# A change to a kernel

A Trainium2 kernel in raw Bass. Each change is traced through the code before it is run; then its result is given, and at the end why.

## The inputs

From the reference program:

~~~python
kernel_name = 'mk_sandwich_d1_jaxref_r4_190b6e'
_drawn_inputs = setup_inputs
def setup_inputs(seed: int=0):
    np.random.seed(seed)
    _w = jnp.asarray
    def _L0_attn_setup():
        import jax, jax.numpy as jnp
        import numpy as np
        H = 16
        def rotate_half(x):
            x1 = x[..., ::2]
            x2 = x[..., 1::2]
            return jnp.concatenate((-x2, x1), axis=-1)
        def rope_cache(n, hd):
            freqs = 10000.0 ** (-jnp.arange(0, hd, 2, dtype=jnp.float32) / hd)
            angles = jnp.arange(n, dtype=jnp.float32)[:, None] * freqs
            sin = jnp.sin(angles)
            cos = jnp.cos(angles)
            sin = jnp.stack([sin, sin], axis=-1).reshape(n, hd)
            cos = jnp.stack([cos, cos], axis=-1).reshape(n, hd)
            return (sin, cos)
        key = jax.random.key(seed)
        k1, k2, k3 = jax.random.split(key, 3)
        dim, inner = (256, 256)
        x = jax.random.normal(k1, (2, 512, dim), dtype=jnp.float32)
        w_qkv = jax.random.normal(k2, (dim, 3 * inner), dtype=jnp.float32) * dim ** (-0.5)
        w_out = jax.random.normal(k3, (inner, dim), dtype=jnp.float32) * inner ** (-0.5)
        b_out = jnp.zeros((dim,), dtype=jnp.float32)
        return {'x': x, 'w_qkv': w_qkv, 'w_out': w_out, 'b_out': b_out}
    _L0_attn_in = _L0_attn_setup()
    def _L0_ffn_setup():
        import jax, jax.numpy as jnp
        import numpy as np
        TOP_K = 2
        key = jax.random.key(seed)
        ks = jax.random.split(key, 7)
        B, L, D, H, E, S = (2, 512, 256, 128, 16, 512)
        s = lambda fan_in: (1.0 / np.sqrt(fan_in)).astype(np.float32)
        return {'x': jax.random.normal(ks[0], (B, L, D), jnp.float32), 'gate_w': jax.random.normal(ks[1], (E, D), jnp.float32) * s(D), 'w1': jax.random.normal(ks[2], (E, H, D), jnp.float32) * s(D), 'w2': jax.random.normal(ks[3], (E, D, H), jnp.float32) * s(H), 'sfc1': jax.random.normal(ks[4], (S, D), jnp.float32) * s(D), 'sfc2': jax.random.normal(ks[5], (S, D), jnp.float32) * s(D), 'sfc3': jax.random.normal(ks[6], (D, S), jnp.float32) * s(S)}
    _L0_ffn_in = _L0_ffn_setup()
    _d = {'L0_attn_x': _L0_attn_in['x'], 'L0_attn_w_qkv': _L0_attn_in['w_qkv'], 'L0_attn_w_out': _L0_attn_in['w_out'], 'L0_attn_b_out': _L0_attn_in['b_out'], 'L0_ffn_gate_w': _L0_ffn_in['gate_w'], 'L0_ffn_w1': _L0_ffn_in['w1'], 'L0_ffn_w2': _L0_ffn_in['w2'], 'L0_ffn_sfc1': _L0_ffn_in['sfc1'], 'L0_ffn_sfc2': _L0_ffn_in['sfc2'], 'L0_ffn_sfc3': _L0_ffn_in['sfc3']}
    _x0 = _d['L0_attn_x']
    _d['L0_attn_x'] = jax.random.normal(jax.random.fold_in(jax.random.key(seed), 1), (8, 512, 256), dtype=_x0.dtype)
    del _x0
    return _d
def setup_inputs(seed=0):
    import zlib
    import numpy as np
    out = dict(_drawn_inputs(seed))
    spreads = {'L0_attn_b_out': (0.0, 0.1)}
    factors = {}
    for name, (base, spread) in spreads.items():
        noise = np.random.default_rng([zlib.crc32(name.encode()), seed]).standard_normal(out[name].shape)
        drawn = base * np.exp(spread * noise) if base else spread * noise
        out[name] = jnp.asarray(drawn.astype(out[name].dtype))
    for name, factor in factors.items():
        out[name] = (out[name] * factor).astype(out[name].dtype)
    return out
~~~

## The kernel

This version passes the check below. Parts that the changes do not touch are left out, as marked.

~~~python
import concourse.bass as bass
from concourse import mybir
from contextlib import ExitStack
B, N, D, H, HD = 8, 512, 256, 16, 16
P = 128
QT = N // P
DC = D // P
GH = 4
NG = H // GH
EPS = 1e-5
F32 = mybir.dt.float32
F32R = mybir.dt.float32r
ALU = mybir.AluOpType
ACT = mybir.ActivationFunctionType
AX = mybir.AxisListType
def later(count):
    return not isinstance(count, int) or count > 0
def attention(nc, ctx, x_in, w_qkv, cos_in, sin_in, ident_in, rows_in, X, O, ident, ident_r):
    def sb(name, shape, dt=F32):
        return ctx.enter_context(nc.sbuf_tensor(name, shape, dt))
    def ps(name):
        return ctx.enter_context(nc.psum_tensor(name, [P, 512], F32))
    def sem(name):
        return ctx.enter_context(nc.semaphore(name))
    w_raw = sb("w_raw", [P, DC, 3 * D])
    w_hi = sb("w_hi", [P, DC, 3 * D], F32R)
    w_lo = sb("w_lo", [P, DC, 3 * D], F32R)
# ... lines 28 to 49 left out
    o_t = sb("o_t", [P, N])
    rden = sb("rden", [P, QT * GH])
# ... lines 52 to 102 left out
    A_JOBS = [("xt", 0), ("xt", 1), ("qk", 0), ("qk", 1), ("qk", 2), ("v", 0), ("qk", 3), ("v", 1)]
# ... lines 104 to 115 left out
    def staging(odd, g, p, kind):
        c0 = (kind == "k") * D + (g * GH + 2 * p) * HD
        src = qk[odd][:, :, c0:c0 + 2 * HD].rearrange("p t (a j) -> p t a j", a=2)
# ... lines 119 to 129 left out
    def sync_engine(sp):
        sp.dma_start(X[:, 0:QT, :], x_v[:, 0:QT, :]).then_inc(x_first, 16)
# ... lines 132 to 135 left out
        for b in range(1, B):
            sp.dma_start(X[:, b * QT:(b + 1) * QT, :], x_v[:, b * QT:(b + 1) * QT, :]).then_inc(x_rest, 16)
# ... lines 138 to 142 left out
    def gpsimd_engine(pool):
# ... lines 144 to 163 left out
        def rope(b, odd, t):
# ... lines 165 to 172 left out
            nc.gpsimd.tensor_tensor(heads(rope_a[:, :]), src, c, ALU.mult).then_inc(rope_part, 1)
            nc.gpsimd.tensor_tensor(heads(rope_b[:, :])[:, :, 0:8], src[:, :, 1::2],
                                    s_[:, 0:8].unsqueeze(1).broadcast_to([P, 2 * H, 8]), ALU.mult).then_inc(rope_part, 1)
            nc.gpsimd.tensor_tensor(heads(rope_b[:, :])[:, :, 8:16], src[:, :, 0::2],
                                    s_[:, 8:16].unsqueeze(1).broadcast_to([P, 2 * H, 8]), ALU.mult).then_inc(rope_part, 1)
            pool.wait_ge(rope_part, n * 3 + 3)
            nc.gpsimd.tensor_tensor(qk[odd][:, t, :], rope_a[:, :], rope_b[:, :], ALU.add).then_inc(qk_done, 1)
# ... lines 180 to 191 left out
    def scalar_engine(act):
        def evacuate_t(G, gp, p, kind, half):
            if kind == "q":
# ... lines 195 to 197 left out
                nc.scalar.copy(q_st[gp][p][:, :], bank_t[:, :]).then_inc(q_done, 1)
            else:
                act.wait_ge(tr_ps, G * 4 + 2 * p + 2)
                rows = slice(64 * half, 64 * half + 64)
                nc.scalar.copy(k_st[gp][p][half][rows, :], bank_t[rows, :]).then_inc(k_done, 1)
        def a_job(b, odd, what, n):
            if what == "xt":
# ... lines 205 to 207 left out
                nc.scalar.copy(xt_hi[:, n, :], bank_a[:, :]).then_inc(xth_done, 1)
            if what == "qk":
# ... lines 210 to 212 left out
                nc.scalar.copy(qk_raw[n % 2][:, :], bank_a[:, :]).then_inc(qk_out, 1)
            if what == "v":
# ... lines 215 to 217 left out
                nc.scalar.copy(v_aug[odd][:, 2 * n:2 * n + 2, :, 0:HD].rearrange("p t h d -> p (t h) d"),
                               bank_a[:, :].rearrange("p (h d) -> p h d", d=HD)).then_inc(v_done, 1)
        def max_job(G, gp, p):
            act.wait_ge(mt_ps, G * 2 + p + 1)
            nc.scalar.copy(q_st[gp][p][:, :], bank_o[:, :]).then_inc(mt_done, 1)
        def out_job(G):
# ... lines 224 to 226 left out
            nc.scalar.copy(o_t[:, :], av[:, :]).then_inc(ot_done, 1)
        act.wait_ge(tables, 48)
        nc.scalar.copy(ident_r[:, :], ident[:, :]).then_inc(w_hi_done, 1)
        act.wait_ge(w_loaded, 16)
        nc.scalar.copy(w_hi[:, :, :], w_raw[:, :, :]).then_inc(w_hi_done, 1)
# ... lines 232 to 266 left out
    def vector_engine(dve):
        def norm_stats(b, t):
            dve.sem_inc(held[0], 1)
            nc.vector.bn_stats(stats[:, t, :], X[:, bass.ds(b * QT + t, 1), :].rearrange("p a d -> p (a d)")).then_inc(stats_done, 1)
# ... lines 271 to 277 left out
        def norm_apply(b, t):
# ... lines 279 to 282 left out
            nc.vector.tensor_scalar(xn[:, t, :], X[:, bass.ds(b * QT + t, 1), :].rearrange("p a d -> p (a d)"),
                                    meanvar[:, t, 0:1], rstd[:, t:t + 1],
                                    ALU.subtract, ALU.mult).then_inc(xn_done, 1)
        def xt_low(b, c):
            dve.wait_ge(xth_done, b * DC + c + 1)
            nc.vector.tensor_tensor(xt_lo[:, c, :], bank_a[:, :], xt_hi[:, c, :].bitcast(F32),
                                    ALU.subtract).then_inc(xtl_done, 1)
        def row_max(G, i, t):
# ... lines 291 to 294 left out
            nc.vector.tensor_reduce(negmax[i // 2][:, t, i % 2:i % 2 + 1], natural[t % 2][:, :], AX.X, ALU.max,
                                    negate=True).then_inc(max_done, 1)
        def max_split(G, gp, p):
# ... lines 298 to 301 left out
            nc.vector.tensor_tensor(place(49, F32R), negmax[p][:, :, :], place(48, F32), ALU.subtract).then_inc(nm_done, 1)
        def stage(b, odd, g, p, kind):
# ... lines 304 to 317 left out
            nc.vector.tensor_tensor(columns(buf, lo, HD, F32R), src, columns(buf, his[0], HD, F32), ALU.subtract).then_inc(staged, 1)
        def normalise(b, g):
# ... lines 320 to 324 left out
            nc.vector.tensor_tensor(
                O[:, bass.ds(b * QT, QT), g * GH * HD:(g + 1) * GH * HD].rearrange("p t (i j) -> p t i j", i=GH),
                view[:, :, 0:HD].rearrange("p (t i) j -> p t i j", t=QT),
                rden[:, :].rearrange("p (t i) -> p t i", t=QT).unsqueeze(3).broadcast_to([P, QT, GH, HD]),
                ALU.mult).then_inc(on_done, 1)
# ... lines 330 to 339 left out
        nc.vector.tensor_tensor(w_lo[:, :, :], w_raw[:, :, :], w_hi[:, :, :].bitcast(F32),
                                ALU.subtract).then_inc(w_split, 1)
# ... lines 342 to 392 left out
    def tensor_engine(pe):
        def a_job(b, what, n):
            if what == "xt":
# ... lines 396 to 416 left out
            terms = [(k, t, c, x, w) for k, t in enumerate(tiles) for c in range(DC)
                     for x, w in ((xt_lo, w_hi), (xt_hi, w_lo), (xt_hi, w_hi))]
            for j, (k, t, c, x, w) in enumerate(terms):
                last = nc.tensor.matmul(bank_a[:, k * width:(k + 1) * width], x[:, c, t * P:(t + 1) * P], w[:, c, cols],
                                        start=j == 0, stop=j == len(terms) - 1, skip_group_check=True)
# ... lines 422 to 531 left out
NT = B * QT
E, HID = 16, 128
S = 512
SC = S // P
U32 = mybir.dt.uint32
TILES = 2 * NT + E
# ... lines 538 to 542 left out
    def step(self, instruction):
        self.n += 1
        instruction.then_inc(self.semaphore, 1)
        self.engine.wait_ge(self.semaphore, self.round * self.per + self.n)
# ... lines 547 to 550 left out
def run_block(nc, sync=None, gpsimd=None, scalar=None, vector=None, tensor=None):
    with nc.Block() as block:
        if sync:
            block.sync(sync)
        if gpsimd:
            block.gpsimd(gpsimd)
        if scalar:
            block.scalar(scalar)
        if vector:
            block.vector(vector)
        if tensor:
            block.tensor(tensor)
def tiles_of(T, b, n=QT):
    return T[:, bass.ds(b * QT, n), :]
def feed_forward(nc, ctx, w_out, b_out, gate_t, experts_t, iota_in, upper_in, steps_in, rows128_in, rows_in, rows_out, out, X, O, ident):
    def sb(name, shape, dt=F32):
        return ctx.enter_context(nc.sbuf_tensor(name, shape, dt))
    def sem(name):
        return ctx.enter_context(nc.semaphore(name))
    W1, W2 = 0, E * DC * HID
    S1 = W2 + E * D
# ... lines 572 to 579 stand in the diff
    ids = sb("ids", [P, NT, 2])
    wts = sb("wts", [P, NT, 2])
    owner_i = sb("owner_i", [1, 4 + TILES], mybir.dt.int32)
    slots_i = sb("slots_i", [P, NT, 2], U32)
    def three(out_ap, pieces, first=True, last=True):
        k = 0
        for st, mv in pieces:
            for a, b in ((st[1], mv[0]), (st[0], mv[1]), (st[0], mv[0])):
                ins = nc.tensor.matmul(out_ap, a, b, start=first and k == 0, stop=last and k == 3 * len(pieces) - 1)
                k += 1
        return ins
    def three_acc(out_ap, st, mv, start, stop):
        for k, (a, b) in enumerate(((st[1], mv[0]), (st[0], mv[1]), (st[0], mv[0]))):
# ... lines 593 to 599 stand in the diff
        return not isinstance(b, int) or 0 <= b < B
    def row_steps(engine, step):
        for s in range(4):
            step(s)
        with engine.Fori(4, B - 1) as s:
            step(s)
        for s in range(B - 1, B + 3):
            step(s)
    with ExitStack() as sub:
        psem = lambda name: sub.enter_context(nc.semaphore("p_" + name))
        sbt = lambda name, shape, dt=F32: sub.enter_context(nc.sbuf_tensor("p_" + name, shape, dt))
        bank = lambda name, shape: sub.enter_context(nc.psum_tensor("p_" + name, shape, F32))
        small_in, small_hi, small_lo, raw_in, raw_hi, raw_lo = (psem(x) for x in "small_in small_hi small_lo raw_in raw_hi raw_lo".split())
        flat_s, ta_s, ha_s, la_s, proj_s, bn1_s, ag1_s, var1_s, pow1_s, nmr1_s = (
            psem(x) for x in "flat ta ha la proj bn1 ag1 var1 pow1 nmr1".split())
        z_s, x1_s, bn2_s, ag2_s, var2_s, pow2_s, nmr2_s = (psem(x) for x in "z x1 bn2 ag2 var2 pow2 nmr2".split())
        x2_s, tc_s, keep_s, hc_s, lc_s, gate_s, lt_s, lg_s, chain_s, gap_s, ratio_s, route_s = (
            psem(x) for x in "x2 tc keep hc lc gate lt lg chain gap ratio route".split())
        halves_s = psem("halves")
        held = [psem(f"held{i}") for i in range(2)]
# ... lines 620 to 622 left out
        raw = sbt("raw", [P, CHUNK])
# ... lines 624 to 632 left out
        lt = sbt("lt", [E, N])
        logits = sbt("logits", [P, QT, E])
# ... lines 635 to 640 left out
        bank_y = [bank(f"y{c}", [P, 2, D]) for c in range(2)]
        bank_c = [bank(f"c{c}", [P, N]) for c in range(DC)]
        bank_g = bank("g", [P, N])
        bank_l = bank("l", [P, QT, E])
        small = lambda c0, n: (small_h[:, c0:c0 + n], small_l[:, c0:c0 + n])
        GW, BIAS = DC * D, DC * D + DC * P
        def sync(sp):
# ... lines 648 to 652 left out
            def step(s):
                if in_row(s):
                    if later(s):
                        sp.wait_ge(raw_lo, s)
                    sp.dma_start(raw[:, :], experts_t[:, bass.ds(s * CHUNK, CHUNK)]).then_inc(raw_in, 16)
            row_steps(sp, step)
        def gpsimd(pool):
            nc.gpsimd.memset(halves[:, :], -0.5).then_inc(halves_s, 1)
            pool.wait_ge(halves_s, 1)
            def step(s):
                if in_row(s - 1):
                    pool.wait_ge(var2_s, s)
                    if later(s - 1):
                        pool.wait_ge(nmr2_s, s - 1)
                        pool.wait_ge(x2_s, (s - 1) * QT)
                    nc.gpsimd.tensor_tensor(rstd[1][:, :], vareps[1][:, :], halves[:, :], ALU.pow).then_inc(pow2_s, 1)
                if in_row(s):
                    pool.wait_ge(var1_s, s + 1)
                    if later(s):
                        pool.wait_ge(z_s, s * QT)
                    nc.gpsimd.tensor_tensor(rstd[0][:, :], vareps[0][:, :], halves[:, :], ALU.pow).then_inc(pow1_s, 1)
                if in_row(s - 2):
                    pool.wait_ge(x2_s, (s - 1) * QT)
# ... lines 676 to 683 stand in the diff
                if later(b):
                    act.wait_ge(ta_s, b * DC)
                nc.scalar.copy(heads[:, :, :], tiles_of(O, b)).then_inc(flat_s, 1)
            def step(s):
                if in_row(s):
                    for c in range(DC):
                        act.wait_ge(ta_s, s * DC + c + 1)
                        if later(s):
                            act.wait_ge(proj_s, s * 2)
                        nc.scalar.copy(ta_hi[:, c, :], bank_a[c][:, :]).then_inc(ha_s, 1)
                b = s - 1
                if in_row(b):
                    act.wait_ge(nmr1_s, b + 1)
                    for t in range(QT):
                        nc.scalar.activation(one(O, b * QT + t), bank_y[t // 2][:, t % 2, :], ACT.Identity,
                                             bias=nmr[0][:, t:t + 1], scale=rstd[0][:, t:t + 1]).then_inc(z_s, 1)
                if in_row(s + 1):
                    copy_heads(s + 1)
                b = s - 2
                if in_row(b):
                    act.wait_ge(nmr2_s, b + 1)
                    if later(b):
                        act.wait_ge(tc_s, b * DC)
                        act.wait_ge(keep_s, b)
                    for t in range(QT):
                        nc.scalar.activation(x2[:, t, :], one(X, b * QT + t), ACT.Identity,
# ... lines 710 to 716 stand in the diff
                        if later(b):
                            act.wait_ge(gate_s, b)
                        nc.scalar.copy(tc_hi[:, c, :], bank_c[c][:, :]).then_inc(hc_s, 1)
                if in_row(s - 3):
                    act.wait_ge(gap_s, s - 2)
                    nc.scalar.activation(ratio[:, :], gap[:, :], ACT.Exp).then_inc(ratio_s, 1)
                if in_row(b):
                    act.wait_ge(gate_s, b + 1)
                    if later(b):
                        act.wait_ge(lg_s, b)
                    nc.scalar.copy(lt[:, :], bank_g[0:E, :]).then_inc(lt_s, 1)
            act.wait_ge(small_in, 80)
            nc.scalar.copy(small_h[:, :], small_raw[:, :]).then_inc(small_hi, 1)
            copy_heads(0)
            row_steps(act, step)
        def vector(dve):
            chain = Chain(dve, chain_s, 5)
# ... lines 734 to 744 left out
            def scale_of_mean(i):
                return nc.vector.scalar_tensor_tensor(nmr[i][:, :], meanvar[i][:, :, 0], -1.0, rstd[i][:, :], ALU.mult, ALU.mult)
            def step(s):
                if in_row(s):
                    for c in range(DC):
                        dve.wait_ge(ha_s, s * DC + c + 1)
                        nc.vector.tensor_tensor(ta_lo[:, c, :], bank_a[c][:, :], ta_hi[:, c, :].bitcast(F32), ALU.subtract).then_inc(la_s, 1)
                e = s - 3
                if in_row(e):
                    chain.start(e)
                    dve.wait_ge(lg_s, e + 1)
                    chain.step(nc.vector.tensor_copy(logits[:, :, :], bank_l[:, :, :]))
# ... lines 757 to 759 left out
                    chain.step(last)
                    nc.vector.tensor_tensor(gap[:, :], top[:, :, 1], top[:, :, 0], ALU.subtract).then_inc(gap_s, 1)
                    for t in range(QT):
                        last = nc.vector.max_index(topi[:, t, :], top[:, t, :], logits[:, t, :])
                    chain.step(last)
                    nc.vector.tensor_copy(ids[:, bass.ds(e * QT, QT), :], topi[:, :, 0:2])
                b = s - 1
                if in_row(b):
                    dve.wait_ge(z_s, b * QT + QT)
                    nc.vector.tensor_tensor(tiles_of(X, b), tiles_of(X, b), tiles_of(O, b), ALU.add).then_inc(x1_s, 1)
                    dve.wait_ge(x1_s, b + 1)
                    statistics(1, b, lambda t: one(X, b * QT + t), bn2_s, ag2_s, var2_s)
                if in_row(s):
                    dve.wait_ge(proj_s, s * 2 + 2)
                    statistics(0, s, lambda t: bank_y[t // 2][:, t % 2, :], bn1_s, ag1_s, var1_s)
                b = s - 2
                if in_row(b):
                    for c in range(DC):
                        dve.wait_ge(hc_s, b * DC + c + 1)
                        nc.vector.tensor_tensor(tc_lo[:, c, :], bank_c[c][:, :], tc_hi[:, c, :].bitcast(F32), ALU.subtract).then_inc(lc_s, 1)
# ... lines 780 to 789 left out
                if in_row(e):
                    dve.wait_ge(ratio_s, e + 1)
                    chain.step(nc.vector.tensor_scalar_add(den[:, :], ratio[:, :], 1.0))
                    chain.step(nc.vector.reciprocal(wts[:, bass.ds(e * QT, QT), 0], den[:, :]))
                    nc.vector.tensor_tensor(wts[:, bass.ds(e * QT, QT), 1], ratio[:, :], wts[:, bass.ds(e * QT, QT), 0], ALU.mult).then_inc(route_s, 1)
# ... lines 795 to 798 left out
            nc.vector.tensor_tensor(small_l[:, :], small_raw[:, :], small_h[:, :].bitcast(F32), ALU.subtract).then_inc(small_lo, 1)
            row_steps(dve, step)
        def tensor(pe):
# ... lines 802 to 811 left out
            def step(s):
                if in_row(s - 3):
                    pe.wait_ge(lt_s, s - 2)
                    if later(s - 3):
                        pe.wait_ge(route_s, s - 3)
                    pe.sem_inc(held[1], 1)
                    for t in range(QT):
                        last = nc.tensor.transpose(bank_l[:, t, :], lt[:, t * P:(t + 1) * P], ident[0:E, 0:E])
                    last.then_inc(lg_s, 1)
                if in_row(s):
                    pe.wait_ge(la_s, s * DC + DC)
                    if later(s):
                        pe.wait_ge(z_s, s * QT)
                    for k in range(2):
                        for t in (2 * k, 2 * k + 1):
                            cols = slice(t * P, (t + 1) * P)
                            for bias_part in (small_l, small_h):
                                nc.tensor.matmul(bank_y[k][:, t % 2, :], first_row[:, :], bias_part[:, BIAS:BIAS + D],
                                                 start=t % 2 == 0 and bias_part is small_l, stop=False, skip_group_check=True)
                            for c in range(DC):
                                last = three_acc(bank_y[k][:, t % 2, :], (ta_hi[:, c, cols], ta_lo[:, c, cols]), small(c * D, D),
                                                 False, t % 2 == 1 and c == DC - 1)
                        last.then_inc(proj_s, 1)
                if in_row(s + 1):
                    transpose_heads(s + 1)
                b = s - 2
                if in_row(b):
                    pe.wait_ge(x2_s, b * QT + QT)
                    if later(b):
                        pe.wait_ge(lc_s, b * DC)
                    transposes(bank_c, x2, tc_s)
                    pe.wait_ge(lc_s, b * DC + DC)
                    if later(b):
                        pe.wait_ge(lt_s, b)
                    three(bank_g[:, :], [(small(GW + c * P, P), (tc_hi[:, c, :], tc_lo[:, c, :])) for c in range(DC)]).then_inc(gate_s, 1)
# ... lines 847 to 850 left out
    with ExitStack() as sub:
        psem = lambda name: sub.enter_context(nc.semaphore(name))
        sbt = lambda name, shape, dt=F32: sub.enter_context(nc.sbuf_tensor(name, shape, dt))
        in_s, hot_s, const_s, pe_s, chain_s, place_s, moved_s, row_s = (psem("s_" + x) for x in "in hot const pe chain place moved row".split())
        hot = [sbt(f"hot{k}", [P, NT, E]) for k in range(2)]
        both = sbt("both", [P, NT, E], F32R)
# ... lines 857 to 859 left out
        run = [sbt(f"run{i}", [P, NT, E]) for i in range(2)]
        count = sbt("count", [P, E])
        needed = sbt("needed", [P, E])
        end = [sbt(f"end{i}", [P, E]) for i in range(2)]
        base = sbt("base", [P, E])
        passed_wide = sbt("passed_wide", [P, E, NT])
        place = sbt("place", [P, NT, E])
        chosen = [sbt(f"chosen{k}", [P, NT, E]) for k in range(2)]
        slots = sbt("slots", [P, NT, 2])
        steps = sbt("steps", [1, TILES])
        passed = sbt("passed", [1, TILES, E])
        owner = sbt("owner", [1, TILES])
        (flat_s, tr_s, hi_s, lo_s, a_s, g_s, silu_s, h_s, hh_s, hl_s, y_s, out_s) = (
            psem("s_" + x) for x in "flat tr hi lo a g silu h hh hl y out".split())
        flat = sbt("flat", [P, QT, D])
        t_hi, t_lo = (sbt(x, [P, DC, N], F32R) for x in ("t_hi", "t_lo"))
        silu = [sbt(f"silu{i}", [P, N]) for i in range(2)]
        h_hi = [sbt(f"h_hi{i}", [P, N], F32R) for i in range(2)]
        h_lo = [sbt(f"h_lo{i}", [P, N], F32R) for i in range(2)]
        bank_t, bank_a, bank_g, bank_y = ([sub.enter_context(nc.psum_tensor(f"s_b{x}{c}", [P, N], F32)) for c in range(2)] for x in "tagy")
        bank_all, bank_in = (bank_y[i][:, :].rearrange("p (t e) -> p t e", e=E) for i in range(2))
# ... lines 881 to 884 left out
        def scalar(act):
            def copy_row(b):
                if later(b):
                    act.wait_ge(tr_s, b * DC)
                nc.scalar.copy(flat[:, :, :], tiles_of(O, b)).then_inc(flat_s, 1)
            def high(b):
                for c in range(DC):
# ... lines 892 to 894 left out
                    nc.scalar.copy(t_hi[:, c, :], bank_t[c][:, :]).then_inc(hi_s, 1)
            def keep(b):
                act.wait_ge(y_s, b * SC + SC)
                act.wait_ge(moved_s, b + 1)
                for k in range(2):
                    nc.scalar.copy(O[:, bass.ds(b * QT + 2 * k, 2), :].rearrange("p t d -> p (t d)"), bank_y[k][:, :]).then_inc(out_s, 1)
            def row(b):
# ... lines 902 to 904 left out
                for n in range(SC):
# ... lines 906 to 909 left out
                    nc.scalar.activation(silu[n % 2][:, :], bank_a[n % 2][:, :], ACT.Silu).then_inc(silu_s, 1)
                    act.wait_ge(h_s, m + 1)
                    if later(m - 1):
                        act.wait_ge(y_s, m - 1)
                    nc.scalar.copy(h_hi[n % 2][:, :], silu[n % 2][:, :]).then_inc(hh_s, 1)
# ... lines 915 to 917 left out
            nc.scalar.copy(upper_r[:, :], upper[:, :]).then_inc(const_s, 1)
# ... lines 919 to 925 left out
        def tensor(pe):
# ... lines 927 to 934 left out
            def first(b, n):
                m = b * SC + n
                if later(m - 1):
                    pe.wait_ge(silu_s, m - 1)
                for base, banks, w_sem, done in ((S1, bank_a, None, a_s), (S2, bank_g, h_s, g_s)):
# ... lines 940 to 942 left out
            def second(b, n):
# ... lines 944 to 950 left out
                for t in range(QT):
                    lhs = (h_hi[n % 2][:, t * P:(t + 1) * P], h_lo[n % 2][:, t * P:(t + 1) * P])
                    last = three_acc(bank_y[t // 2][:, (t % 2) * D:(t % 2 + 1) * D], lhs, weight(S3 + n * D, D),
                                     n == 0 and t % 2 == 0, n == SC - 1)
                last.then_inc(y_s, 1)
# ... lines 956 to 968 left out
            nc.tensor.matmul(bank_y[0][:, :], ones_r[:, :], m, start=True, stop=True).then_inc(pe_s, 1)
            nc.tensor.matmul(bank_y[1][:, :], upper_r[:, :], m, start=True, stop=True).then_inc(pe_s, 1)
# ... lines 971 to 974 left out
        def vector(dve):
            chain = Chain(dve, chain_s, 0)
            chain.start(0)
            experts = iota[:, :].unsqueeze(1).broadcast_to([P, NT, E])
            for k in range(2):
                chain.step(nc.vector.tensor_tensor(hot[k][:, :, :], experts, ids[:, :, k:k + 1].broadcast_to([P, NT, E]), ALU.is_equal))
            nc.vector.tensor_tensor(both[:, :, :], hot[0][:, :, :], hot[1][:, :, :], ALU.add).then_inc(hot_s, 1)
            dve.wait_ge(pe_s, 1)
            chain.step(nc.vector.tensor_copy(run[0][:, :, :], bank_all))
            src = 0
            for shift in (1, 2, 4, 8, 16):
                nc.vector.tensor_copy(run[1 - src][:, 0:shift, :], run[src][:, 0:shift, :])
                chain.step(nc.vector.tensor_tensor(run[1 - src][:, shift:NT, :], run[src][:, shift:NT, :], run[src][:, 0:NT - shift, :], ALU.add))
# ... lines 988 to 990 left out
            chain.step(nc.vector.tensor_tensor(wide, total.unsqueeze(2).broadcast_to([P, E, NT]), rows128[:, :].unsqueeze(1).broadcast_to([P, E, NT]), ALU.is_gt))
            chain.step(nc.vector.tensor_reduce(end[0][:, :], wide, AX.X, ALU.add))
            chain.step(nc.vector.tensor_copy(needed[:, :], end[0][:, :]))
            es = 0
            for shift in (1, 2, 4, 8):
                nc.vector.tensor_copy(end[1 - es][:, 0:shift], end[es][:, 0:shift])
                chain.step(nc.vector.tensor_tensor(end[1 - es][:, shift:E], end[es][:, shift:E], end[es][:, 0:E - shift], ALU.add))
                es = 1 - es
# ... lines 999 to 1005 stand in the diff
            dve.wait_ge(pe_s, 2)
            chain.step(nc.vector.tensor_tensor(place[:, :, :], bank_in, base[:, :].unsqueeze(1).broadcast_to([P, NT, E]), ALU.add))
            chain.step(nc.vector.tensor_tensor(place[:, 1:NT, :], place[:, 1:NT, :], run[src][:, 0:NT - 1, :], ALU.add))
            for k in range(2):
                chain.step(nc.vector.tensor_tensor(chosen[k][:, :, :], hot[k][:, :, :], place[:, :, :], ALU.mult))
            for k in range(2):
                chain.step(nc.vector.tensor_reduce(slots[:, :, k], chosen[k][:, :, :], AX.X, ALU.add))
            nc.vector.tensor_copy(slots_i[:, :, :], slots[:, :, :]).then_inc(place_s, 1)
            def low(b):
                for c in range(DC):
                    dve.wait_ge(hi_s, b * DC + c + 1)
                    nc.vector.tensor_tensor(t_lo[:, c, :], bank_t[c][:, :], t_hi[:, c, :].bitcast(F32), ALU.subtract).then_inc(lo_s, 1)
            def row(b):
                low(b)
                for n in range(SC):
                    m = b * SC + n
                    dve.wait_ge(silu_s, m + 1)
                    dve.wait_ge(g_s, m + 1)
                    nc.vector.tensor_tensor(silu[n % 2][:, :], silu[n % 2][:, :], bank_g[n % 2][:, :], ALU.mult).then_inc(h_s, 1)
                    dve.wait_ge(hh_s, m + 1)
                    nc.vector.tensor_tensor(h_lo[n % 2][:, :], silu[n % 2][:, :], h_hi[n % 2][:, :].bitcast(F32), ALU.subtract).then_inc(hl_s, 1)
            for_rows(dve, row)
        def gpsimd(pool):
            pool.wait_ge(place_s, 1)
            for b in range(B):
                for t in range(b * QT, b * QT + QT):
                    for k in range(2):
                        nc.gpsimd.indirect_dma_start(out=rows_in, out_offset=bass.IndirectOffsetOnAxis(ap=slots_i[:, t, k:k + 1], axis=0),
                                                     in_=O[:, t, :], in_offset=None).then_inc(row_s, 16)
                pool.wait_ge(row_s, 16 * QT * 2 * (b + 1))
                pool.sem_inc(moved_s, 1)
        run_block(nc, sync=sync, gpsimd=gpsimd, scalar=scalar, vector=vector, tensor=tensor)
# ... lines 1038 to 1050 stand in the diff
        y = [sbt(f"m_y{i}", [P, 4, D]) for i in range(2)]
        bank = lambda name: [sub.enter_context(nc.psum_tensor(f"m_{name}{i}", [P, D], F32)) for i in range(2)]
        bank_x, bank_h, bank_g, bank_y = bank("bx"), bank("bh"), bank("bg"), bank("by")
        def for_tiles(engine, step, lag):
            for s in range(8):
                step(s, s, 0)
            with engine.Fori(1, TILES // 8) as eight:
                for i in range(8):
                    step(eight * 8 + i, i, eight)
            for s in range(TILES, TILES + lag):
                step(s, s % 8, TILES // 8)
        def valid(s):
            return not isinstance(s, int) or 0 <= s < TILES
        in_v = rows_in.rearrange("(n f p) d -> n p f d", f=4, p=P)
        out_v = rows_out.rearrange("(n f p) d -> n p f d", f=4, p=P)
        def sync(sp):
            def load(four, half, round_):
                if later(round_):
                    sp.wait_ge(xt_s, (four - 1) * 4)
                sp.dma_start(rows[half][:, :, :], in_v[bass.ds(four, 1)].rearrange("a p f d -> p (a f) d")).then_inc(load_s[half], 16)
            load(0, 0, 0)
            load(1, 1, 0)
            with sp.Fori(1, TILES // 8) as eight:
                for half in range(2):
                    load(eight * 2 + half, half, eight)
        def gpsimd(pool):
            def store(four, half):
                pool.wait_ge(yb_s, four * 4 + 4)
                pool.dma_start(out_v[bass.ds(four, 1)].rearrange("a p f d -> p (a f) d"), y[half][:, :, :]).then_inc(store_s[half], 16)
            with pool.Fori(0, TILES // 8) as eight:
                for half in range(2):
                    store(eight * 2 + half, half)
            for half in range(2):
                pool.wait_ge(store_s[half], 16 * (TILES // 8))
        def scalar(act):
            def step(s, i, eight):
                if valid(s):
                    act.wait_ge(xt_s, s + 1)
# ... lines 1089 to 1121 stand in the diff
                if i == 0:
                    if valid(s - 4):
# ... lines 1124 to 1130 stand in the diff
                        pe.wait_ge(xlo_s, s - 1)
                    for c in range(DC):
                        last = nc.tensor.transpose(bank_x[i % 2][:, c * P:(c + 1) * P], rows[i // 4][:, i % 4, c * P:(c + 1) * P], ident[:, :])
                    last.then_inc(xt_s, 1)
                if valid(s - 1):
                    q = (i - 1) % 2
# ... lines 1137 to 1149 stand in the diff
                    if later(s - 3):
                        pe.wait_ge(glo_s, s - 3)
                    nc.tensor.transpose(bank_g[i % 2][:, 0:P], g[i % 2][:, :], ident[:, :]).then_inc(gt_s, 1)
                if valid(s - 3):
                    q = (i - 3) % 2
                    at = expert_of(i - 3)
                    pe.wait_ge(glo_s, s - 2)
# ... lines 1157 to 1163 stand in the diff
    with ExitStack() as sub:
        psem = lambda name: sub.enter_context(nc.semaphore("e_" + name))
        sbt = lambda name, shape, dt=F32: sub.enter_context(nc.sbuf_tensor("e_" + name, shape, dt))
        (sum0_s, sum_s, bn_s, ag_s, var_s, pow_s, nmr_s, z_s, res_s, out_s, held) = (
            psem(x) for x in "sum0 sum bn ag var pow nmr z res out held".split())
        rows_s = [psem(f"rows{i}") for i in range(2)]
        picked = [[[sbt(f"picked{i}{t}{k}", [P, D]) for k in range(2)] for t in range(QT)] for i in range(2)]
        stats = sbt("stats", [P, QT, 6])
        meanvar = sbt("meanvar", [P, QT, 2])
# ... lines 1173 to 1182 left out
        def sync(sp):
            def row(b):
                sp.wait_ge(res_s, b + 1)
                sp.dma_start(out_v[:, bass.ds(b * QT, QT), :], tiles_of(X, b)).then_inc(out_s, 16)
            for_rows(sp, row)
            sp.wait_ge(out_s, 16 * B)
        def gpsimd(pool):
# ... lines 1190 to 1194 left out
            for b in range(B):
                for t in range(QT):
                    if b > 1:
                        pool.wait_ge(sum_s, (b - 2) * QT + t + 1)
                    for k in range(2):
                        nc.gpsimd.indirect_dma_start(out=picked[b % 2][t][k][:, :], out_offset=None, in_=rows_out,
                                                     in_offset=bass.IndirectOffsetOnAxis(ap=slots_i[:, b * QT + t, k:k + 1], axis=0)).then_inc(rows_s[b % 2], 16)
# ... lines 1202 to 1211 left out
        def vector(dve):
            def add_rows(b, odd):
                dve.wait_ge(rows_s[odd], (b - odd + 2) * QT * 16)
                for k, done in ((0, sum0_s), (1, sum_s)):
                    for t in range(QT):
# ... lines 1217 to 1219 left out
                        nc.vector.scalar_tensor_tensor(one(O, n), picked[odd][t][k][:, :], wts[:, bass.ds(n, 1), k],
                                                       one(O, n), ALU.mult, ALU.add).then_inc(done, 1)
# ... lines 1222 to 1237 left out
                nc.vector.scalar_tensor_tensor(nmr[:, :], meanvar[:, :, 0], -1.0, rstd[:, :], ALU.mult, ALU.mult).then_inc(nmr_s, 1)
            def residual(b):
                dve.wait_ge(z_s, b * QT + QT)
                nc.vector.tensor_tensor(tiles_of(X, b), tiles_of(X, b), tiles_of(O, b), ALU.add).then_inc(res_s, 1)
# ... lines 1242 to 1248 left out
def transformer_layer(nc, x, w_qkv, w_out, b_out, gate_t, experts_t, cos, sin, ident_in, iota,
                      upper, steps, rows128, rows_in, rows_out, out):
    with ExitStack() as ctx:
        X = ctx.enter_context(nc.sbuf_tensor("X", [P, NT, D], F32))
# ... lines 1253 to 1255 left out
        with ExitStack() as sub:
            sync, gpsimd, scalar, vector, tensor = attention(nc, sub, x, w_qkv, cos, sin, ident_in, rows_in,
                                                               X, O, ident, ident_r)
            run_block(nc, sync, gpsimd, scalar, vector, tensor)
        with ExitStack() as sub:
            feed_forward(nc, sub, w_out, b_out, gate_t, experts_t, iota, upper, steps,
                         rows128, rows_in, rows_out, out, X, O, ident)
def kernel(L0_attn_x, L0_attn_w_qkv, L0_attn_w_out, L0_attn_b_out, L0_ffn_gate_w, L0_ffn_w1, L0_ffn_w2,
# ... lines 1264 to 1273 left out
    gate[:, 0:E] = np.asarray(L0_ffn_gate_w).T
# ... lines 1275 to 1278 left out
    inputs = {
# ... lines 1280 to 1284 left out
        "experts_t": np.concatenate([
            w1.reshape(E, HID, DC, P).transpose(3, 0, 2, 1).reshape(P, -1),
# ... lines 1287 to 1294 left out
        "iota": np.tile(np.arange(E, dtype=np.float32), (P, 1)),
# ... lines 1296 to 1304 left out
~~~

## The check

Each version is built for the chip and then run in the instruction-level simulator with its race detector on. The run must end, and the outputs must be finite and agree with the reference within bounds. A version can fail by a data race, a semaphore race, a deadlock, NaN or inf, wrong values, a read of memory that it has not written, or a refusal by the build. The simulator fills memory that was never written with NaN and refuses most reads of bytes that still belong to an earlier tile.

## Change 1, to the kernel above

~~~diff
--- before.py
+++ after.py
@@ -572,8 +572,7 @@
     S2, S3 = S1 + DC * S, S1 + 2 * DC * S
     ALL = S3 + SC * D
     CHUNK = ALL // B
-    w_hi = sb("weights_hi", [P, ALL], F32R)
-    w_lo = sb("weights_lo", [P, ALL], F32R)
+    weights = sb("weights", [P, ALL // P, 2, P], F32R)
     iota = sb("iota", [P, E])
     rows128 = sb("rows128", [P, NT])
     halves = sb("halves32", [P, QT])
@@ -593,7 +592,10 @@
             ins = nc.tensor.matmul(out_ap, a, b, start=start and k == 0, stop=stop and k == 2, skip_group_check=True)
         return ins
     def weight(c0, n):
-        return w_hi[:, c0:c0 + n], w_lo[:, c0:c0 + n]
+        return [weights[:, c0 // P:(c0 + n) // P, k, :].rearrange("p a r -> p (a r)") if n == P else
+                weights[:, c0 // P:(c0 + n) // P, k, :] for k in range(2)]
+    def chunk(s, k):
+        return weights[:, bass.ds(s * (CHUNK // P), CHUNK // P), k, :]
     def one(T, n):
         return T[:, bass.ds(n, 1), :].rearrange("p a d -> p (a d)")
     def in_row(b):
@@ -676,8 +678,7 @@
                     nc.gpsimd.tensor_copy(tiles_of(O, s - 2), x2[:, :, :]).then_inc(keep_s, 1)
                 if in_row(s):
                     pool.wait_ge(raw_hi, s + 1)
-                    nc.gpsimd.tensor_tensor(w_lo[:, bass.ds(s * CHUNK, CHUNK)], raw[:, :],
-                                            w_hi[:, bass.ds(s * CHUNK, CHUNK)].bitcast(F32), ALU.subtract).then_inc(raw_lo, 1)
+                    nc.gpsimd.tensor_tensor(chunk(s, 1), raw[:, :].rearrange("p (a r) -> p a r", r=P), chunk(s, 0).bitcast(F32), ALU.subtract).then_inc(raw_lo, 1)
             row_steps(pool, step)
         def scalar(act):
             def copy_heads(b):
@@ -710,7 +711,7 @@
                                              bias=nmr[1][:, t:t + 1], scale=rstd[1][:, t:t + 1]).then_inc(x2_s, 1)
                 if in_row(s):
                     act.wait_ge(raw_in, (s + 1) * 16)
-                    nc.scalar.copy(w_hi[:, bass.ds(s * CHUNK, CHUNK)], raw[:, :]).then_inc(raw_hi, 1)
+                    nc.scalar.copy(chunk(s, 0), raw[:, :].rearrange("p (a r) -> p a r", r=P)).then_inc(raw_hi, 1)
                 if in_row(b):
                     for c in range(DC):
                         act.wait_ge(tc_s, b * DC + c + 1)
@@ -999,7 +1000,7 @@
             nc.vector.tensor_tensor(passed[:, :, :], steps[:, :].unsqueeze(2).broadcast_to([1, TILES, E]), end[es][0:1, :].unsqueeze(1).broadcast_to([1, TILES, E]), ALU.is_ge).then_inc(hot_s, 1)
             dve.wait_ge(hot_s, 2)
             chain.step(nc.vector.tensor_reduce(owner[:, :], passed[:, :, :], AX.X, ALU.add))
-            chain.step(nc.vector.tensor_scalar(owner[:, :], owner[:, :], float(E - 1), float(D), ALU.min, ALU.mult))
+            chain.step(nc.vector.tensor_scalar(owner[:, :], owner[:, :], float(E - 1), float(D // P), ALU.min, ALU.mult))
             chain.step(nc.vector.tensor_copy(owner_i[:, 4:], owner[:, :]))
             chain.step(nc.vector.tensor_tensor(base[:, :], end[es][:, :], needed[:, :], ALU.subtract))
             chain.step(nc.vector.tensor_scalar_mul(base[:, :], base[:, :], float(P)))
@@ -1038,13 +1039,14 @@
     with ExitStack() as sub:
         psem = lambda name: sub.enter_context(nc.semaphore(name))
         sbt = lambda name, shape, dt=F32: sub.enter_context(nc.sbuf_tensor(name, shape, dt))
-        (xt_s, xhi_s, xlo_s, h_s, silu_s, gt_s, ghi_s, glo_s, y_s, yb_s) = (
-            psem("m_" + x) for x in "xt xhi xlo h silu gt ghi glo y yb".split())
+        (xt_s, xhi_s, xlo_s, h_s, pre_s, silu_s, gt_s, ghi_s, glo_s, y_s, yb_s) = (
+            psem("m_" + x) for x in "xt xhi xlo h pre silu gt ghi glo y yb".split())
         load_s = [psem(f"m_load{i}") for i in range(2)]
         store_s = [psem(f"m_store{i}") for i in range(2)]
         rows = [sbt(f"m_rows{i}", [P, 4, D]) for i in range(2)]
         x_hi = [sbt(f"m_xhi{i}", [P, D], F32R) for i in range(2)]
         x_lo = [sbt(f"m_xlo{i}", [P, D], F32R) for i in range(2)]
+        pre = [sbt(f"m_pre{i}", [P, HID]) for i in range(2)]
         g = [sbt(f"m_g{i}", [P, HID]) for i in range(2)]
         g_hi = [sbt(f"m_ghi{i}", [P, P], F32R) for i in range(2)]
         g_lo = [sbt(f"m_glo{i}", [P, P], F32R) for i in range(2)]
@@ -1089,33 +1091,40 @@
                     if later(s - 1):
                         act.wait_ge(h_s, s - 1)
                     nc.scalar.copy(x_hi[i % 2][:, :], bank_x[i % 2][:, :]).then_inc(xhi_s, 1)
+                if valid(s - 4):
+                    j = (i - 4) % 8
+                    before = eight if j < 4 else eight - 1
+                    act.wait_ge(y_s, s - 3)
+                    if j % 4 == 0 and later(before):
+                        act.wait_ge(store_s[j // 4], before * 16)
+                    nc.scalar.copy(y[j // 4][:, j % 4, :], bank_y[j % 2][:, :]).then_inc(yb_s, 1)
                 if valid(s - 1):
-                    act.wait_ge(h_s, s)
+                    act.wait_ge(pre_s, s)
                     if later(s - 2):
                         act.wait_ge(gt_s, s - 2)
-                    nc.scalar.activation(g[(i - 1) % 2][:, :], bank_h[(i - 1) % 2][:, 0:HID], ACT.Silu).then_inc(silu_s, 1)
+                    nc.scalar.activation(g[(i - 1) % 2][:, :], pre[(i - 1) % 2][:, :], ACT.Silu).then_inc(silu_s, 1)
                 if valid(s - 2):
                     act.wait_ge(gt_s, s - 1)
                     if later(s - 3):
                         act.wait_ge(y_s, s - 3)
                     nc.scalar.copy(g_hi[i % 2][:, :], bank_g[i % 2][:, 0:P]).then_inc(ghi_s, 1)
-            for_tiles(act, step, 2)
+            for_tiles(act, step, 4)
         def vector(dve):
             def step(s, i, eight):
+                if valid(s - 1):
+                    q = (i - 1) % 2
+                    dve.wait_ge(h_s, s)
+                    if later(s - 2):
+                        dve.wait_ge(silu_s, s - 2)
+                    nc.vector.tensor_copy(pre[q][:, :], bank_h[q][:, 0:HID])
+                    nc.vector.tensor_tensor(pre[q][:, :], pre[q][:, :], bank_h[q][:, HID:], ALU.add).then_inc(pre_s, 1)
                 if valid(s):
                     dve.wait_ge(xhi_s, s + 1)
                     nc.vector.tensor_tensor(x_lo[i % 2][:, :], bank_x[i % 2][:, :], x_hi[i % 2][:, :].bitcast(F32), ALU.subtract).then_inc(xlo_s, 1)
                 if valid(s - 2):
                     dve.wait_ge(ghi_s, s - 1)
                     nc.vector.tensor_tensor(g_lo[i % 2][:, :], bank_g[i % 2][:, 0:P], g_hi[i % 2][:, :].bitcast(F32), ALU.subtract).then_inc(glo_s, 1)
-                if valid(s - 3):
-                    dve.wait_ge(y_s, s - 2)
-                    j = (i - 3) % 8
-                    before = eight if j < 5 else eight - 1
-                    if j % 4 == 0 and later(before):
-                        dve.wait_ge(store_s[j // 4], before * 16)
-                    nc.vector.tensor_copy(y[j // 4][:, j % 4, :], bank_y[j % 2][:, :]).then_inc(yb_s, 1)
-            for_tiles(dve, step, 3)
+            for_tiles(dve, step, 2)
         def tensor(pe):
             at_r = [pe.alloc_register(name=f"expert_at{j}") for j in range(12)]
             def step(s, i, eight):
@@ -1124,7 +1133,7 @@
                         pe.load(at_r[0:4], owner_i[0:1, bass.ds(s, 4)])
                     if valid(s):
                         pe.load(at_r[4:12], owner_i[0:1, bass.ds(s + 4, 8)])
-                expert_of = lambda j: pe.snap(at_r[4 + j], min_val=0, max_val=(E - 1) * D)
+                expert_of = lambda j: pe.snap(at_r[4 + j], min_val=0, max_val=(E - 1) * (D // P))
                 if valid(s):
                     pe.wait_ge(load_s[i // 4], (eight + 1) * 16)
                     if later(s - 1):
@@ -1137,13 +1146,12 @@
                     at = expert_of(i - 1)
                     pe.wait_ge(xlo_s, s)
                     if later(s - 2):
-                        pe.wait_ge(silu_s, s - 2)
-                    k = 0
-                    for c in range(DC):
-                        for a, b in ((x_lo, 0), (x_hi, 1), (x_hi, 0)):
-                            last = nc.tensor.matmul(bank_h[q][:, 0:HID], a[q][:, c * P:(c + 1) * P], (w_hi, w_lo)[b][:, bass.ds(at + (W1 + c * HID), HID)],
-                                                    start=k == 0, stop=k == 5)
-                            k += 1
+                        pe.wait_ge(pre_s, s - 2)
+                    terms = [(x, c) for c in range(DC) for x in (x_lo, x_hi)]
+                    for k, (x, c) in enumerate(terms):
+                        block = weights[:, bass.ds(at + (W1 // P + c), 1), :, :].rearrange("p a k r -> p (a k r)")
+                        last = nc.tensor.matmul(bank_h[q][:, :], x[q][:, c * P:(c + 1) * P], block,
+                                                start=k == 0, stop=k == len(terms) - 1)
                     last.then_inc(h_s, 1)
                 if valid(s - 2):
                     pe.wait_ge(silu_s, s - 1)
@@ -1157,7 +1165,7 @@
                     if later(s - 4):
                         pe.wait_ge(yb_s, s - 4)
                     for k, (a, b) in enumerate(((g_lo, 0), (g_hi, 1), (g_hi, 0))):
-                        last = nc.tensor.matmul(bank_y[q][:, :], a[q][:, :], (w_hi, w_lo)[b][:, bass.ds(at + W2, D)], start=k == 0, stop=k == 2)
+                        last = nc.tensor.matmul(bank_y[q][:, :], a[q][:, :], weights[:, bass.ds(at + W2 // P, D // P), b, :], start=k == 0, stop=k == 2)
                     last.then_inc(y_s, 1)
             for_tiles(pe, step, 3)
         run_block(nc, sync=sync, gpsimd=gpsimd, scalar=scalar, vector=vector, tensor=tensor)
~~~

### Trace

1. The diff, hunk by hunk.
   - `w_hi`/`w_lo` become one `weights` [P, ALL // P, 2, P].
   - `weight` and the new `chunk` take slices of it.
   - The gpsimd low part goes through `chunk(s, 1)`.
   - The scalar high part goes through `chunk(s, 0)`.
   - The `owner` multiplier changes from `D` to `D // P`.
   - New semaphore `pre_s` and new buffers `pre[2]` [P, HID].
   - ACT takes over the `bank_y` to `y` copy, its silu reads `pre`, and its lag becomes 4.
   - DVE adds the two halves of `bank_h` into `pre`, loses the `y` copy, and its lag becomes 2.
   - The register bound becomes `(E - 1) * (D // P)`.
   - PE writes all 256 columns of `bank_h` in four matmuls, waiting on `pre_s`.
   - The second expert matmul reads `weights[:, bass.ds(at + W2 // P, D // P), b, :]`.

2. Layout. E*DC*HID = 16*2*128 = 4096 = W2, S1 = 8192, S2 = 9216, S3 = 10240, ALL = 11264, which is 88 blocks of 128. CHUNK = 1408 = 11 blocks exactly. `chunk(7, k)` covers blocks 77 to 87, so all 88 blocks are written for both k. Total bytes equal the two old tensors: 88*2*128*4 = 90112 per partition. New space is only `pre`, 2*512 bytes. Closed.

3. Who writes `weights` before the first read? The high part is written by `nc.scalar.copy(chunk(s, 0), ...)`, followed by `raw_hi`. The low part waits `pool.wait_ge(raw_hi, s + 1)` and increments `raw_lo`. All eight rows run in the first block, as before, and the readers are in later blocks. Shapes are [P, 11, 128] on both sides. Closed.

4. Expert addressing. `owner` is min(count, 15) times 2, so at most 30, which matches the register bound. W1 for expert e starts at column 256e, which is block 2e, and `at + W1 // P + c` gives 2e + c. W2 starts at block 32, and `at + W2 // P` with length 2 gives 32 + 2e and 33 + 2e, at most 63. Both are in range and match the old columns. Closed.

5. Operands of the matmuls. `block` is one block of k = 0 and 1 side by side, 256 contiguous elements, for an output of [P, 256]: 1 KiB, within a bank. The W2 and S3 moving operands are now [P, 2, 128] with a step of 256 between blocks against a flat [P, 256] output. The element counts agree and the partition stays in dim 0. Whether the builder wants equal shapes is not visible in the printed lines; no finding rests on it.

6. Values of the first product. Terms are `x_lo` and `x_hi` for c = 0, 1. Columns 0 to 127 collect (x_lo + x_hi)·w_hi, and columns 128 to 255 collect (x_lo + x_hi)·w_lo. Their sum is the old three terms plus the tiny x_lo·w_lo. `start=k == 0` covers all 256 columns, and the other three matmuls add there. The sum is right provided that DVE's addition sees both halves.

7. The `y` copy on ACT. At step s it handles tile s-4.
   - s = 4: `wait_ge(y_s, 1)`, j = 0, `before` = 0, no store wait.
   - s = 8, i = 0, eight = 1: j = 4, `before` = 0, wait on `store_s[1]` for 0, which passes at once.
   - s = 12, eight = 1: j = 0, `before` = 1, wait on `store_s[0]` for 16, so tiles 0 to 3 have left `y[0]`.
   - s = 83, i = 3, eight = 10: tile 79, j = 7.

   With TILES = 80 and lag 4, every tile is copied. `y[j // 4][:, j % 4, :]` and `bank_y[j % 2]` follow tile s-4. `store` waits for `yb_s` of four*4 + 4. Closed.

8. Could the reordered engines wait in a circle? At step s ACT wants y of tile s-4, which PE issues at its step s-1 after `glo_s` of s-3; DVE gives that at step s-1 from ACT's `ghi_s` at step s-1. PE's y of tile s-3 wants `yb_s` of s-4, tile s-5, copied at ACT's step s-1. DVE's `wait_ge(h_s, s)` needs h of tile s-1, from PE's step s, which needs `xlo_s` of s, from DVE's step s-1. ACT's silu needs `pre_s` of s, from DVE's same step, while the x_hi it gates was already issued above. Every edge goes to an earlier step or an earlier place in the same step. No cycle.

9. Reuse of `bank_h` and `pre`. PE writes `bank_h[q]` for tile s-1 after `wait_ge(pre_s, s - 2)`, which covers tile s-3, the same parity. DVE writes `pre[q]` after `wait_ge(silu_s, s - 2)`, again tile s-3. ACT reads `pre` after `wait_ge(pre_s, s)`. At s = 1, 2 the waits are skipped or `later` is false, and both buffers are fresh. The cross-engine side closes.

10. Inside DVE. The two new instructions are `nc.vector.tensor_copy(pre[q][:, :], bank_h[q][:, 0:HID])` and then `nc.vector.tensor_tensor(pre[q][:, :], pre[q][:, :], bank_h[q][:, HID:], ALU.add).then_inc(pre_s, 1)`. Operand legality: one PSUM input and one SBUF input, both starting at partition 0, so this is allowed; the copy exists because a second PSUM input would read as zeros. Ordering: the addition reads the 512 bytes per partition that the copy has just written. Does anything make it wait? The copy carries no `then_inc`, and no `wait_ge` stands between the two lines.

11. Does queue order on DVE make that safe? The Trainium skill's VectorE page says that the drain between two Vector operations does not make a same-engine read after write safe: a following operation was measured to read the writer's last columns stale without a semaphore. Here the reader starts on exactly that tile, 128 columns wide.

12. Is there another reason that would order them? Nothing stands between them, and no held instruction is forced by a quadrant change, since all operands start at partition 0. Elsewhere a dependent pair on one engine is split by a wait: `.then_inc(x1_s, 1)` then `dve.wait_ge(x1_s, b + 1)`; `pool.wait_ge(rope_part, n * 3 + 3)`; `chain.step`, whose body waits on its own increment. The unguarded pair of `tensor_copy(run[1 - src][:, 0:shift, :] ...)` and the next addition touches disjoint slices, so it is no counterexample. The new pair is a true dependency left bare.

13. The remaining places. `pre_s` has one writer, the addition, and its counts fit. DVE's `x_lo` write for tile s comes after `xhi_s` of s+1, and ACT had waited `h_s` of s-1 before that, so tile s-2's matmuls are done. `g` and `g_lo` keep their waits. No second fault appears.

14. Weighing. Layout, addresses, counts and cross-engine waits close. The bare write and read of `pre[q]` on VectorE occurs for every tile and does not depend on the schedule, so the race detector should meet it at the first tile of the expert block. Wrong values would be its consequence on a chip, but the unordered access comes first. The small doubt is the unseen rule for the three-dimensional moving operand. The forecast is a data race on `pre`.

Verdict before the run: it fails with a data race (chance of passing: 5 in 100).

### Result

The version failed with a data race.

~~~text
RaceCondition: Single-core race (core 0)
READ(m_pre0) without proper synchronization with prior op WRITE(m_pre0) which is DVE instruction #1712, but this READ is only synchronized with DVE instructions through #1711.
Prior Instruction I-12454 : DVE TensorCopy wait:S[m_h]>=1 out=[dt.float32@m_pre0_set:[[128, 128], [1, 128]]] in=[dt.float32@m_bh0_set:[[256, 128], [1, 128]]] 
Current Instruction I-12455 : DVE TensorTensor out=[dt.float32@m_pre0_set:[[128, 128], [1, 128]]] in=[dt.float32@m_pre0_set:[[128, 128], [1, 128]], dt.float32@m_bh0_set+128:[[256, 128], [1, 128]]] op=AluOpType.add  update:S[m_pre]++1
~~~

## Trying a fix

Steps 10 to 12 found this: READ(m_pre0) is the addition I-12455, and the prior WRITE(m_pre0), DVE instruction #1712, is the copy I-12454. The addition is synchronized only through #1711. The copy needs an increment of its own, awaited before the addition.

~~~diff
--- before.py
+++ after.py
@@ -1040,6 +1040,6 @@
         psem = lambda name: sub.enter_context(nc.semaphore(name))
         sbt = lambda name, shape, dt=F32: sub.enter_context(nc.sbuf_tensor(name, shape, dt))
-        (xt_s, xhi_s, xlo_s, h_s, pre_s, silu_s, gt_s, ghi_s, glo_s, y_s, yb_s) = (
-            psem("m_" + x) for x in "xt xhi xlo h pre silu gt ghi glo y yb".split())
+        (xt_s, xhi_s, xlo_s, h_s, copied_s, pre_s, silu_s, gt_s, ghi_s, glo_s, y_s, yb_s) = (
+            psem("m_" + x) for x in "xt xhi xlo h copied pre silu gt ghi glo y yb".split())
         load_s = [psem(f"m_load{i}") for i in range(2)]
         store_s = [psem(f"m_store{i}") for i in range(2)]
@@ -1117,5 +1117,6 @@
                     if later(s - 2):
                         dve.wait_ge(silu_s, s - 2)
-                    nc.vector.tensor_copy(pre[q][:, :], bank_h[q][:, 0:HID])
+                    nc.vector.tensor_copy(pre[q][:, :], bank_h[q][:, 0:HID]).then_inc(copied_s, 1)
+                    dve.wait_ge(copied_s, s)
                     nc.vector.tensor_tensor(pre[q][:, :], pre[q][:, :], bank_h[q][:, HID:], ALU.add).then_inc(pre_s, 1)
                 if valid(s):
~~~

The copy for tile s-1 is number s on `copied_s`, so waiting for s admits the addition only after that write. No later copy can increment before the wait passes, and the wait depends only on the copy just issued, so it adds no cycle. One more semaphore is taken and no SBUF. The remaining risk is a fault later in the expert block that this early stop hid; the traced counts and addresses close. Chance of passing: 90 in 100.

The patched version passed the check.

The patched version passes: the awaited increment on the copy orders the read of `pre[q]`, so the patch cures the fault for every tile; it was not run on a chip. It gives up no part of the change. VectorE only waits for its own copy before the addition, and the order is no more than the dependency needs. The printed lines show no other place to mend. The feared hidden fault did not appear.

## Why change 1 failed

The rule is the one of the Trainium skill's VectorE page: the drain between two Vector operations does not make a same-engine read after write safe. Before the change no such pair existed: ScalarE's silu read `bank_h` itself, behind `act.wait_ge(h_s, s)`. A chip would be exposed too, since the page records a `tensor_copy` seeing the tail of a tile just written stale. This exact float32 pair was not run on one.

The trace in hindsight. Steps 10 to 12 decided it and hold.

Step 8 goes wrong in one place: `glo_s` of s-3 comes from DVE's step s-2, after ACT's `ghi_s` at step s-2, not from step s-1. The edge goes one step further back than stated, so the finding of no cycle stands. Step 9 holds: at s = 1 and 2 `later(s - 2)` is false, so the reuse waits are skipped, while the unconditional `wait_ge(h_s, s)` and `wait_ge(pre_s, s)` still run.

Step 5 left open the moving operand `weights[:, bass.ds(at + W2 // P, D // P), b, :]` against a flat output. The patched version keeps it and passes, which settles that the build accepts it. The patched version also keeps the ACT copy and the lags of steps 1 and 7.

To carry over. When a change splits one VectorE operation into two that pass a value through a buffer, or adds such a pair, check that a wait that proves the write complete, such as one on an increment made by the writer or by a VectorE operation after it, or an explicit drain, stands before the reader, because queue order and the automatic drain between two Vector operations do not make the read safe. The copy into `run[1 - src][:, 0:shift, :]` is covered in this second way, by the increment that `chain.step` puts on the addition after it.
